# A change to a kernel

A Trainium2 kernel in Tile for eight cores. Each change is traced through the code before it is run; then its result is given, and at the end why.

## The inputs

From the reference program:

~~~python
kernel_name = 'mk_xattn_seq_d1_seqx_r4_dbc7b7'
~~~

The reference program's inputs, by name, type and shape, before any split over the cores:

~~~text
x: bfloat16 [16, 128, 320]
ctx_2048: bfloat16 [16, 128, 512]
L0_xattn_to_q_w: bfloat16 [320, 320]
L0_xattn_to_k_w: bfloat16 [512, 320]
L0_xattn_to_v_w: bfloat16 [512, 320]
L0_xattn_to_k_object_w: bfloat16 [512, 320]
L0_xattn_to_v_object_w: bfloat16 [512, 320]
L0_xattn_to_k_others_w: bfloat16 [512, 320]
L0_xattn_to_v_others_w: bfloat16 [512, 320]
L0_xattn_to_k_ip_w: bfloat16 [512, 320]
L0_xattn_to_v_ip_w: bfloat16 [512, 320]
L0_xattn_to_out_w: bfloat16 [320, 320]
L0_xattn_to_out_b: bfloat16 [320]
~~~

## The kernel

This version passes the check below.

~~~python
import concourse.bass as bass
from concourse import mybir
from concourse.libnrt import (
    PhysicalAddress,
    get_dma_mask_from_physical,
    logical_to_physical_core_id,
)
BF = mybir.dt.bfloat16
F32 = mybir.dt.float32
I32 = mybir.dt.int32
U32 = mybir.dt.uint32
AF = mybir.ActivationFunctionType
ALU = mybir.AluOpType
AX = mybir.AxisListType
ET = mybir.EngineType
ALL = [list(range(8))]
MESH = ("core_a", "core_b", "hbm")
SAFE = 64.0
LO = [0, 77, 120, 124, 128]
SMALL = ["L0_xattn_to_k_object_w", "L0_xattn_to_k_others_w",
         "L0_xattn_to_v_object_w", "L0_xattn_to_v_others_w"]
def _tiles():
    out = []
    for g in (0, 1):
        out.append([[(j, 2 * g + ii, e, 8 * j + 2 * (2 * g + ii) + e, 4 * j + 2 * ii + e)
                     for j in (0, 1) for e in (0, 1)] for ii in (0, 1)])
    out.append([[(2, 2 + ii, e, 16 + 2 * ii + e, 2 * ii + e) for e in (0, 1)] for ii in (0, 1)])
    return out
TILES = _tiles()
def input_shard_spec():
    spec = {"x": (MESH, None, None)}
    for n in SMALL:
        spec[n] = (None, MESH)
    return spec
def kernel(tc, ins, outs):
    nc = tc.nc
    out = outs[0]
    x, ctx = ins["x"], ins["ctx_2048"]
    W = {k: ins["L0_xattn_" + k] for k in
         ("to_q_w", "to_k_w", "to_v_w", "to_k_ip_w", "to_v_ip_w", "to_out_w", "to_out_b")}
    with tc.manual_schedule(), \
            tc.tile_pool(name="c", bufs=1) as cp, tc.tile_pool(name="w", bufs=4) as wp, \
            tc.tile_pool(name="zs", bufs=4, space=bass.MemoryType.PSUM) as zs, \
            tc.tile_pool(name="zo", bufs=2, space=bass.MemoryType.PSUM) as zo, \
            tc.tile_pool(name="zm", bufs=2, space=bass.MemoryType.PSUM) as zm:
        T = lambda name, shape, dt=BF: cp.tile([128] + shape, dt, name=name)
        S = lambda shape, dt=F32: zs.tile([128] + shape, dt, tag="s", name="s")
        O = lambda shape, dt=F32: zo.tile([128] + shape, dt, tag="o", name="o")
        M = lambda shape, dt=F32: zm.tile([128] + shape, dt, tag="m", name="m")
        ctxs = T("ctxs", [512])
        nc.scalar.dma_start(out=ctxs[:], in_=ctx[:, 77:85, :])
        wsm = T("wsm", [4, 4, 40])
        for m, n in enumerate(SMALL):
            [nc.sync, nc.scalar][m % 2].dma_start(out=wsm[:, m], in_=ins[n].rearrange("(p j) d -> p j d", j=4))
        pid = nc.sync.partition_id()
        ct = T("ct", [2, 512])
        nc.sync.dma_start(out=ct[:], in_=ctx[bass.ds(pid * 2, 2), :, :].rearrange("b t c -> t b c"))
        xs = T("xs", [2, 320])
        nc.scalar.dma_start(out=xs[:], in_=x.rearrange("b t c -> t b c"))
        wq = cp.tile([80, 4, 320], BF, name="wq")
        nc.scalar.dma_start(out=wq[:], in_=W["to_q_w"].rearrange("(p j) d -> p j d", j=4))
        wkt, wki, wvt, wvi = [T(n, [4, 320]) for n in ("to_k_w", "to_k_ip_w", "to_v_w", "to_v_ip_w")]
        def loadw(t, name):
            nc.sync.dma_start(out=t[:], in_=W[name].rearrange("(p j) d -> p j d", j=4))
        loadw(wkt, "to_k_w")
        loadw(wki, "to_k_ip_w")
        warm = T("warm", [1], F32)
        nc.gpsimd.memset(warm[:], 0.0)
        pmf = T("pmf", [128], I32)
        nc.gpsimd.iota(pmf[:], [[-1, 128]], base=0, channel_multiplier=1)
        nc.scalar.activation(warm[:], warm[:], AF.Exp)
        wz = T("wz", [512])
        nc.vector.memset(wz[:].bitcast(U32), 0)
        wps = M([512])
        def spin(n, cols=512):
            for _ in range(n):
                nc.tensor.matmul(wps[:, 0:cols], wz[:, 0:128], wz[:, 0:cols], start=True, stop=True)
        kvs = T("kvs", [2, 2, 320])
        nc.vector.memset(kvs[:].rearrange("p a b c -> p (a b c)").bitcast(U32), 0)
        ident = T("ident", [128])
        nc.vector.tensor_scalar(ident[:], pmf[:], 0, None, op0=ALU.is_equal)
        pidx = pmf[:, 0:1]
        pb = T("pb", [2], I32)
        nc.vector.tensor_scalar(pb[:, 0:1], pidx, 4, None, op0=ALU.bitwise_and)
        nc.vector.tensor_scalar(pb[:, 1:2], pidx, 16, None, op0=ALU.bitwise_and)
        msk = T("msk", [4], F32)
        nc.vector.tensor_scalar(msk[:, 0:1], pb[:, 0:1], 0, None, op0=ALU.is_equal)
        nc.vector.tensor_scalar(msk[:, 1:2], pb[:, 0:1], 4, None, op0=ALU.is_equal)
        nc.vector.tensor_scalar(msk[:, 2:3], pb[:, 1:2], 0, None, op0=ALU.is_equal)
        nc.vector.tensor_scalar(msk[:, 3:4], pb[:, 1:2], 16, None, op0=ALU.is_equal)
        cti = T("cti", [4, 2, 128])
        nc.vector.memset(cti[:].rearrange("p a b c -> p (a b c)").bitcast(U32), 0)
        vb = T("vb", [2, 20, 4, 16])
        nc.vector.memset(vb[:].rearrange("p a b c d -> p (a b c d)").bitcast(U32), 0)
        on = T("on", [2, 3, 4, 128])
        nc.gpsimd.memset(on[:, :, 2, :, 64:128], 0.0)
        ot = T("ot", [2, 3, 128])
        nc.gpsimd.memset(ot[64:128, :, 2], 1.0)
        gat = T("gat", [8, 2, 320])
        ctsT = T("ctsT", [4, 128])
        ctT = T("ctT", [4, 2, 77])
        xt = cp.tile([80, 4, 2, 128], BF, name="xt")
        fidx = T("fidx", [128], I32)
        nc.gpsimd.iota(fidx[:], [[1, 128]], base=0, channel_multiplier=0)
        ones = T("ones", [128])
        nc.gpsimd.memset(ones[:], 1.0)
        si = T("si", [6], I32)
        nc.gpsimd.iota(si[:], [[-4, 6]], base=128, channel_multiplier=1)
        negT = T("negT", [2, 128])
        nc.gpsimd.memset(negT[:], 0.0)
        spin(5)
        tp = O([4, 128], BF)
        for j in range(4):
            nc.tensor.transpose(tp[:, j], ctxs[:, j::4], ident[:])
        nc.vector.tensor_copy(ctsT[:], tp[:])
        ge = T("ge", [5], F32)
        for s, lo in enumerate(LO):
            nc.vector.tensor_scalar(ge[:, s:s + 1], pidx, lo, None, op0=ALU.is_ge)
        seg = T("seg", [4], F32)
        nc.vector.tensor_tensor(seg[:], ge[:, 0:4], ge[:, 1:5], op=ALU.subtract)
        segb = T("segb", [4])
        nc.vector.tensor_copy(segb[:], seg[:])
        hp = T("hp", [129], I32)
        nc.vector.tensor_scalar(hp[:, 0:128], fidx[:], 4, None, op0=ALU.logical_shift_right)
        nc.vector.tensor_scalar(hp[:, 128:129], pidx, 4, None, op0=ALU.logical_shift_right)
        hpf = T("hpf", [1], F32)
        nc.vector.tensor_copy(hpf[:], hp[:, 128:129])
        blk = T("blk", [128])
        nc.vector.tensor_scalar(blk[:], hp[:, 0:128], hpf[:], None, op0=ALU.is_equal)
        spin(2)
        sp = O([4, 40])
        for j in range(4):
            nc.tensor.matmul(sp[:], ctsT[:, j], wsm[:, :, j], start=j == 0, stop=j == 3)
        stmp = T("stmp", [2, 40], F32)
        ssb = T("ssb", [2, 40])
        nc.vector.tensor_scalar(stmp[:], sp[:, 0::2], msk[:, 0:1], None, op0=ALU.mult)
        nc.vector.scalar_tensor_tensor(ssb[:], sp[:, 1::2], msk[:, 1:2], stmp[:],
                                       op0=ALU.mult, op1=ALU.add)
        with tc.collective(replica_groups=ALL, shared_outs=[kvs[:]], sems=1) as cc:
            tot = 0
            for w in (0, 1):
                tot += cc.remote_dma_broadcast_einops(
                    kvs[120:128, w].rearrange("q b (R d) -> q b R d", R=8), ssb[:, w],
                    remote_sem=cc.sems[0], rearrange="R (S b q) d -> S q b R d",
                    sizes={"b": 2, "q": 8})
            cc.wait_inc(cc.sems[0], tot, acquire=[kvs[:]])
        nc.vector.tensor_copy(wvt[:, 0, 0:1], ssb[:, 0, 0:1])
        loadw(wvt, "to_v_w")
        loadw(wvi, "to_v_ip_w")
        wo = T("wo", [3, 320])
        for j in (0, 1):
            nc.sync.dma_start(out=wo[64 * j:64 * j + 64, 0:2],
                              in_=W["to_out_w"][128 * j:128 * j + 128].rearrange("(g r) c -> r g c", g=2))
        nc.sync.dma_start(out=wo[0:64, 2], in_=W["to_out_w"][256:320])
        nc.sync.dma_start(out=wo[64:65, 2], in_=W["to_out_b"][:].unsqueeze(0))
        for b in (0, 1):
            xp = S([4, 128], BF)
            for j in range(4):
                nc.tensor.transpose(xp[0:80, j], xs[:, b, j::4], ident[:])
            nc.scalar.copy(xt[:, :, b], xp[0:80])
        spin(1)
        for b in (0, 1):
            tp = S([4, 128], BF)
            for j in range(4):
                nc.tensor.transpose(tp[:, j], ct[:, b, j::4], ident[:])
            nc.vector.tensor_copy(ctT[:, :, b], tp[:, :, 0:77])
            nc.scalar.copy(cti[:, :, b, 77:120], tp[:, :, 85:128])
        qT = T("qT", [3, 2, 128])
        amax = T("amax", [6], F32)
        kT = T("kT", [3, 2, 128])
        ke = [[T("ke%d%d" % (j, e), [2, 128]) for e in (0, 1)] for j in range(3)]
        for j in range(3):
            lo = min(128 * j, 192)
            qp = [O, O, M][j]([2, 128])
            for c in range(4):
                nc.tensor.matmul(qp[:], wq[:, c, lo:lo + 128], xt[:, c], start=c == 0, stop=c == 3)
            nc.scalar.copy(qT[:, j], qp[:])
            nc.vector.tensor_reduce(amax[:, j:j + 1], qT[:, j], axis=AX.XY, op=ALU.max, apply_absolute_value=True)
        sm = T("sm", [6], I32)
        nc.vector.tensor_scalar(sm[:], si[:], 31, None, op0=ALU.bitwise_and)
        ind = T("ind", [6, 128])
        for s in range(4):
            nc.vector.tensor_scalar(ind[:, :, LO[s]:LO[s + 1]],
                                    sm[:].unsqueeze(2).broadcast_to([128, 6, LO[s + 1] - LO[s]]),
                                    s, None, op0=ALU.is_equal)
        kps = [S([2, 128]) for j in range(3)]
        for w, rhs, lo_, hi_ in ((wkt, ctT[:], 0, 77), (wki, cti[:, :, :, 77:120], 77, 120)):
            for j in range(3):
                lo = min(128 * j, 192)
                for c in range(4):
                    nc.tensor.matmul(kps[j][:, :, lo_:hi_], w[:, c, lo:lo + 128], rhs[:, c],
                                     start=c == 0, stop=c == 3)
        for j in range(3):
            lo = min(128 * j, 192)
            for b in (0, 1):
                nc.tensor.matmul(kps[j][:, b, 120:128], kvs[:, 0, b, lo:lo + 128], ident[:, 120:128],
                                 start=True, stop=True)
            nc.scalar.copy(kT[:, j], kps[j][:])
            if j < 2:
                for e in (0, 1):
                    nc.vector.tensor_scalar(ke[j][e][:], kT[:, j], msk[:, 2 + e:3 + e], None, op0=ALU.mult)
        def vproj(s, b, ring, evac):
            m = 77 if s == 0 else 128
            vp = ring([20, 16])
            for c in range(4):
                nc.tensor.matmul(vp[0:m], [ctT, cti][s][:, c, b, 0:m], [wvt, wvi][s][:, c],
                                 start=c == 0, stop=c == 3)
            evac(vb[0:m, b, :, s], vp[0:m])
        steps = [(b, g) for b in (0, 1) for g in range(3)]
        pt, st = {}, {}
        osb = T("osb", [2, 320])
        def scores(n, shift):
            b, g = steps[n]
            st[n] = [S([4, 128]) for ii in (0, 1)]
            for k in range(len(TILES[g][0])):
                for ii in (0, 1):
                    j, i, e, h, slot = TILES[g][ii][k]
                    r = slice(32 * i, 32 * i + 32)
                    nc.tensor.matmul(st[n][ii][:, k], ke[j][e][r, b], qT[r, j, b], start=True, stop=not shift)
                    if shift:
                        nc.tensor.matmul(st[n][ii][:, k], ind[r, 2 * j + e], negT[r, b], start=False, stop=True)
        def expo(n):
            m = len(TILES[steps[n][1]][0])
            if n not in pt:
                pt[n] = wp.tile([128, 2, 4, 128], BF, tag="pt", name="pt")
            for ii in (0, 1):
                nc.scalar.activation(pt[n][:, ii, 0:m], st[n][ii][:, 0:m], AF.Exp, scale=0.25)
        def maxima(b):
            negm = T("negm%d" % b, [4, 8, 4])
            nc.vector.memset(negm[:], 0.0)
            for banks in TILES:
                for heads in banks:
                    sq = S([4, 128])
                    for k, (j, i, e, h, slot) in enumerate(heads):
                        r = slice(32 * i, 32 * i + 32)
                        nc.tensor.matmul(sq[:, k], qT[r, j, b], ke[j][e][r, b], start=True, stop=True)
                    n, i, t = len(heads), heads[0][1], 2 * heads[0][0]
                    for s in range(4):
                        nc.vector.tensor_reduce(negm[:, i, t:t + n, s], sq[:, 0:n, LO[s]:LO[s + 1]],
                                                axis=AX.X, op=ALU.max, negate=True)
            tp = M([128], BF)
            nc.tensor.transpose(tp[:], negm[:].rearrange("p i s t -> p (i s t)"), ident[:])
            nc.vector.tensor_copy(negT[:, b], tp[:])
        def pv(n):
            b, g = steps[n]
            m = 2 * len(TILES[g][0])
            lt = M([8, 4])
            heads = [(ii, k) + TILES[g][ii][k][3:] for ii in (0, 1) for k in range(m // 2)]
            for ii, k, h, slot in heads:
                nc.tensor.matmul(lt[:, slot], pt[n][:, ii, k], segb[:], start=True, stop=True)
            rl = wp.tile([128, 8, 4], F32, tag="rl", name="rl")
            nc.vector.reciprocal(rl[:, 0:m], lt[:, 0:m])
            o = O([8, 4, 16])
            for ii, k, h, slot in heads:
                nc.tensor.matmul(o[:, slot], pt[n][:, ii, k], vb[:, b, h], start=True, stop=True)
            nc.vector.tensor_tensor(
                on[:, b, g, :, 0:16 * m].rearrange("p s (h d) -> p h s d", d=16), o[:, 0:m],
                rl[:, 0:m].unsqueeze(3).broadcast_to([128, m, 4, 16]), op=ALU.mult)
        def comb(n):
            b, g = steps[n]
            op = M([128])
            for s in range(4):
                nc.tensor.matmul(op[:], on[:, b, g, s], ident[:], start=s == 0, stop=s == 3)
            m = 128 if g < 2 else 64
            nc.scalar.copy(ot[0:m, b, g], op[0:m])
        fp = {}
        def proj(b, g):
            if g < 0:
                fp[b] = [S([160]) for c in (0, 1)]
            for c in (0, 1):
                cs = slice(160 * c, 160 * c + 160)
                if g < 0:
                    nc.tensor.matmul(fp[b][c][:], ident[:], xs[:, b, cs], start=True, stop=False)
                    continue
                m = 128 if g < 2 else 65
                nc.tensor.matmul(fp[b][c][:], ot[0:m, b, g], wo[0:m, g, cs], start=False, stop=g == 2)
                if g == 2:
                    [nc.vector.tensor_copy, nc.scalar.copy][c](osb[:, b, cs], fp[b][c][:])
        for b in (0, 1):
            for s in (2, 3):
                nc.gpsimd.tensor_scalar(vb[96:128, b, :, s],
                                        kvs[96:128, 1, b].rearrange("p (h d) -> p h d", d=16),
                                        seg[96:128, s:s + 1], None, op0=ALU.mult)
        vproj(0, 0, O, nc.scalar.copy)
        scores(0, False)
        expo(0)
        nc.vector.tensor_reduce(amax[:, 3:6], kT[:].rearrange("p j b k -> p j (b k)"), axis=AX.X, op=ALU.max,
                                apply_absolute_value=True)
        aprod = T("aprod", [3])
        nc.vector.tensor_tensor(aprod[:], amax[:, 0:3], amax[:, 3:6], op=ALU.mult)
        for e in (0, 1):
            nc.vector.tensor_scalar(ke[2][e][:], kT[:, 2], msk[:, 2 + e:3 + e], None, op0=ALU.mult)
        scores(1, False)
        expo(1)
        vproj(1, 0, O, nc.vector.tensor_copy)
        bnd = M([8])
        nc.tensor.matmul(bnd[:, 0:3], blk[:], aprod[:], start=True, stop=True)
        ok = T("ok", [3])
        nc.vector.tensor_scalar(ok[:], bnd[:, 0:3], 4.0 * SAFE, None, op0=ALU.is_le)
        vproj(0, 1, M, nc.vector.tensor_copy)
        cnt = M([1])
        for j in range(3):
            nc.tensor.matmul(cnt[:], ones[:], ok[:, j:j + 1], start=j == 0, stop=j == 2)
        cnti = T("cnti", [1], I32)
        nc.vector.tensor_copy(cnti[:], cnt[:])
        scores(2, False)
        expo(2)
        pv(0)
        safe = nc.values_load(cnti[0:1, 0:1], engines=(ET.PE, ET.Activation, ET.DVE), min_val=0, max_val=384)
        with tc.If(safe < 384, preferred_fallthrough_block=False):
            for b in (0, 1):
                maxima(b)
            for n in range(3):
                scores(n, True)
                expo(n)
            pv(0)
        scores(3, True)
        expo(3)
        pv(1)
        scores(4, True)
        vproj(1, 1, M, nc.vector.tensor_copy)
        comb(0)
        expo(4)
        pv(2)
        scores(5, True)
        comb(1)
        expo(5)
        pv(3)
        comb(2)
        pv(4)
        for g in range(-1, 3):
            proj(0, g)
        comb(3)
        pv(5)
        proj(1, -1)
        proj(1, 0)
        comb(4)
        proj(1, 1)
        comb(5)
        proj(1, 2)
        with tc.collective(replica_groups=ALL, shared_outs=[gat[:]], sems=4) as cc:
            for arm in tc.SwitchCoreId([ET.Pool], n=128):
                rank = arm.logical % 8
                phys = lambda r: logical_to_physical_core_id(arm.logical - rank + r, arm.node_id_4)
                dst = phys(0)
                pa_ = PhysicalAddress.from_phys(dst, node_id=arm.node_id_4)
                for b in (0, 1):
                    if rank:
                        cc.remote_dma(gat[:, rank, b], osb[:, b], remote_sem=cc.sems[2 * b + rank // 4],
                                      dma_engine_mask=get_dma_mask_from_physical(phys(rank), dst),
                                      pid=pa_.pnc, routing_id=pa_.rid)
                if rank == 0:
                    cc.wait_entry_barrier(synchronizes=[gat[:]])
                    for b in (0, 1):
                        for f, ranks in enumerate((range(1, 4), range(4, 8))):
                            n = sum(bin(get_dma_mask_from_physical(phys(r), dst)).count("1") for r in ranks)
                            cc.wait_inc(cc.sems[2 * b + f], n, acquire=[gat[:, ranks[0]:ranks[-1] + 1, b]])
        ov = out[:, :, :].rearrange("(r b) t c -> b t r c", b=2)
        with tc.If(pid == 0):
            for b in (0, 1):
                nc.sync.dma_start(out=ov[b][:, 0], in_=osb[:, b])
                for lo, hi in ((1, 4), (4, 8)):
                    nc.sync.dma_start(out=ov[b][:, lo:hi], in_=gat[:, lo:hi, b])
~~~

## The check

Each version is built for the chip and then run in the instruction-level simulator with its race detector on. The run must end, and the outputs must be finite and agree with the reference within bounds. A version can fail by a data race, a semaphore race, a deadlock, NaN or inf, wrong values, a read of memory that it has not written, or a refusal by the build. The simulator fills memory that was never written with NaN and refuses most reads of bytes that still belong to an earlier tile. Tile gives a tile its slot at its first write; tiles of one tag take their slots in the order in which the code first writes them, while other ready work may be reordered; a deadlock over slots is found when the kernel is built. The race detector takes semaphore waits and drains, with what follows from them, as order. Queue order serves between TensorE's matmuls and transposes, except in the row-tile case below; on another engine it does not order a compute instruction's write after an earlier compute instruction's read, whatever the distance. It also counts as data races, when nothing orders them, two engines on one PSUM bank and 32-partition quadrant, reads included; two matmuls from different row tiles of one tiling mode into one bank and quadrant; and two Pool instructions in which different Q7 cores both read or both write the same 16 partitions, the cores being counted from each operand's start partition. A wait on an engine's compute instruction covers its earlier compute instructions. Most reads of SBUF or PSUM bytes last written under another tensor's name are refused, padding included.

## Change 1, to the kernel above

~~~diff
--- before.py
+++ after.py
@@ -199,19 +199,24 @@
             if j < 2:
                 for e in (0, 1):
                     nc.vector.tensor_scalar(ke[j][e][:], kT[:, j], msk[:, 2 + e:3 + e], None, op0=ALU.mult)
+        vp = {}
         def vproj(s, b, ring, evac):
             m = 77 if s == 0 else 128
-            vp = ring([20, 16])
+            vp[s, b] = ring([20, 16])
             for c in range(4):
-                nc.tensor.matmul(vp[0:m], [ctT, cti][s][:, c, b, 0:m], [wvt, wvi][s][:, c],
+                nc.tensor.matmul(vp[s, b][0:m], [ctT, cti][s][:, c, b, 0:m], [wvt, wvi][s][:, c],
                                  start=c == 0, stop=c == 3)
-            evac(vb[0:m, b, :, s], vp[0:m])
+            if evac is not None:
+                vevac(s, b, evac)
+        def vevac(s, b, evac):
+            m = 77 if s == 0 else 128
+            evac(vb[0:m, b, :, s], vp[s, b][0:m])
         steps = [(b, g) for b in (0, 1) for g in range(3)]
         pt, st = {}, {}
         osb = T("osb", [2, 320])
-        def scores(n, shift):
+        def scores(n, shift, ring=S):
             b, g = steps[n]
-            st[n] = [S([4, 128]) for ii in (0, 1)]
+            st[n] = [ring([4, 128]) for ii in (0, 1)]
             for k in range(len(TILES[g][0])):
                 for ii in (0, 1):
                     j, i, e, h, slot = TILES[g][ii][k]
@@ -230,7 +235,7 @@
             nc.vector.memset(negm[:], 0.0)
             for banks in TILES:
                 for heads in banks:
-                    sq = S([4, 128])
+                    sq = M([4, 128])
                     for k, (j, i, e, h, slot) in enumerate(heads):
                         r = slice(32 * i, 32 * i + 32)
                         nc.tensor.matmul(sq[:, k], qT[r, j, b], ke[j][e][r, b], start=True, stop=True)
@@ -288,32 +293,33 @@
                                 apply_absolute_value=True)
         aprod = T("aprod", [3])
         nc.vector.tensor_tensor(aprod[:], amax[:, 0:3], amax[:, 3:6], op=ALU.mult)
-        for e in (0, 1):
-            nc.vector.tensor_scalar(ke[2][e][:], kT[:, 2], msk[:, 2 + e:3 + e], None, op0=ALU.mult)
         scores(1, False)
         expo(1)
-        vproj(1, 0, O, nc.vector.tensor_copy)
         bnd = M([8])
         nc.tensor.matmul(bnd[:, 0:3], blk[:], aprod[:], start=True, stop=True)
         ok = T("ok", [3])
         nc.vector.tensor_scalar(ok[:], bnd[:, 0:3], 4.0 * SAFE, None, op0=ALU.is_le)
-        vproj(0, 1, M, nc.vector.tensor_copy)
+        vproj(1, 0, O, None)
         cnt = M([1])
         for j in range(3):
             nc.tensor.matmul(cnt[:], ones[:], ok[:, j:j + 1], start=j == 0, stop=j == 2)
         cnti = T("cnti", [1], I32)
         nc.vector.tensor_copy(cnti[:], cnt[:])
-        scores(2, False)
-        expo(2)
-        pv(0)
+        for e in (0, 1):
+            nc.vector.tensor_scalar(ke[2][e][:], kT[:, 2], msk[:, 2 + e:3 + e], None, op0=ALU.mult)
+        vproj(0, 1, O, None)
         safe = nc.values_load(cnti[0:1, 0:1], engines=(ET.PE, ET.Activation, ET.DVE), min_val=0, max_val=384)
         with tc.If(safe < 384, preferred_fallthrough_block=False):
             for b in (0, 1):
                 maxima(b)
-            for n in range(3):
-                scores(n, True)
+            for n in (0, 1):
+                scores(n, True, M)
                 expo(n)
-            pv(0)
+        vevac(1, 0, nc.vector.tensor_copy)
+        scores(2, True)
+        expo(2)
+        pv(0)
+        vevac(0, 1, nc.vector.tensor_copy)
         scores(3, True)
         expo(3)
         pv(1)
~~~

### Trace

1. The diff, in order.
 - `vproj` stores its PSUM tile in a dict `vp[s, b]`. The copy into `vb` becomes `vevac`, which `vproj` skips when `evac` is None.
 - `scores` gains `ring=S`.
 - `maxima`: `sq` moves from tag "s" to tag "m".
 - The two `ke[2][e]` masks move from before `scores(1, False)` to after `cnti`.
 - `vproj(1, 0)` moves after `ok`, on ring O, with no evacuation. `vproj(0, 1)` moves after the masks, from ring M to O, with no evacuation.
 - `scores(2, False)`, `expo(2)` and the first `pv(0)` are removed.
 - Inside the If, `scores` runs for n = 0, 1 on ring M, and `pv(0)` leaves.
 - After the If come `vevac(1, 0)`, `scores(2, True)`, `expo(2)`, `pv(0)`, `vevac(0, 1)`.

2. Names. `vp[s, b] = ring([20, 16])` is a subscript store on an outer dict, so no local binding shadows it. `vevac` is defined before the first call, `vproj(0, 0, O, nc.scalar.copy)`. `vevac` recomputes m: 77 for s = 0, 128 for s = 1, as `vproj` does. The later `vproj(1, 1, M, nc.vector.tensor_copy)` passes a non-None evac and copies at once. Closed by `if evac is not None: vevac(s, b, evac)`.

3. Tag "o", 2 slots. First writes run: `tp`, `sp`, `qp` for j = 0 and 1, vp[0,0], vp[1,0], vp[0,1], then `o` of pv(0). vp[0,0] is freed by its ScalarE copy before the If. vp[1,0] and vp[0,1] then hold both slots through the If. Does anything in the If ask for tag "o"? `maxima` takes M, `scores(n, True, M)` takes M, and `expo` takes no PSUM tile. None does. After it, `o = O([8, 4, 16])` in pv(0) needs one slot, and `vevac(1, 0, nc.vector.tensor_copy)` stands earlier and frees vp[1,0]. pv(1)'s `o` can use the slot freed by `vevac(0, 1, ...)` or by pv(0)'s multiply, both earlier on VectorE. No cycle.

4. Tag "m", 2 slots. Order: wps (last written by `spin(1)`), qp for j = 2, bnd, cnt, then in the If for each b six `sq` and one `tp`, then two tiles each for scores(0) and scores(1); after it lt of pv(0), and so on. bnd is released by the `ok` compare and cnt by the `cnti` copy, both on VectorE before `values_load`. With both slots free, the first `sq` takes one and the second the other. The third waits for the four `tensor_reduce` of the first, which need only that `sq`'s matmuls. Each later one repeats this, and `tp` follows the sixth.

5. Does scores(0) with two M tiles wedge on `tp`? After maxima(1) the slots hold the last `sq` and `tp`. st[0][0] takes the sq slot once reduced, and st[0][1] waits for `nc.vector.tensor_copy(negT[:, b], tp[:])`. That copy depends on the transpose, which precedes on TensorE. The shift matmul on st[0][0] needs negT[:, 0], written by the copy for b = 0. Then scores(1)'s two tiles wait for the two activations of the shifted `expo(0)`, already issued to ScalarE, which need only scores(0). No wait points forward. After the If, `lt` in pv(0) needs a slot that shifted `expo(1)` frees. Closed.

6. Tag "s", 4 slots. scores(0) and scores(1) before the If take four slots as the three kps tiles are freed by the `kT` copies. In the If, `st[n]` is rebound to M tiles, but the S tiles' only readers, the first `expo(0)` and `expo(1)`, were issued earlier. scores(2) after the If reuses the slots that the first `expo(0)` released, and scores(3) those of `expo(1)`. The If no longer writes tag "s", so there is less to wait for.

7. PSUM banks and row tiles. The Trainium skill's PSUM page says that two TensorE writes from different row tiles of one tiling mode into one bank and quadrant collide when nothing orders them. Could an M tile mix row tiles? In `scores` one bank ii holds one i: g = 0, ii = 0 gives i = 0 for all four (j, e); g = 1, ii = 1 gives i = 3; g = 2 gives i = 2 or 3. In `maxima` each `heads` list again has one i. The shift matmul uses the same `r`. Successive tiles in one slot with different i are separated by the VectorE or ScalarE read that releases the earlier tile. Full-row matmuls (cnt, lt, transposes) are likewise separated. Two engines on one bank through different tiles would require two live tiles in one slot, which the slots exclude.

8. Accumulation. For each k, the start matmul is followed directly by the shift matmul on the same columns, before the next k's start clears the bank's bits. A finished column is not accumulated into again, so clearing bits leaves its data. Ring M changes nothing in that sequence. vp[1,0] and vp[0,1] each finish their four-matmul group in their own bank before the If, so nothing there clears them.

9. Moved `ke[2]`. Who reads it before the new position? scores(0) and scores(1) walk TILES[0] and TILES[1], j in (0, 1), so neither reads ke[2]. `maxima` reads it through TILES[2], and scores(2) after the If. Both follow the two masks. Closed by `steps[n]` giving g = 0 and 1.

10. scores(2, True) on both branches. It reads `ind` and `negT[r, b]` with b = 0. `nc.gpsimd.memset(negT[:], 0.0)` writes negT whole, and the loop over LO from 0 to 128 fills `ind`, so nothing unwritten is read. In the safe case the shift adds zero, equal to the removed scores(2, False). In the unsafe case maxima(0) and maxima(1) have filled negT, so the result equals the old in-branch scores(2, True).

11. pt tiles. pt[0] and pt[1] get slots at the unshifted expo before the If, and the `if n not in pt` test keeps the same tiles inside it. pt[2] is first written after the If, outside any branch, so its write is unconditional. Four slots hold pt[0] to pt[3]. pt[4] waits for pv(0) and pt[5] for pv(1), each earlier. The If rewrites pt[0] with no reader between, and both writes are ScalarE activations of one function; no PE read is pending on the first values. Does pv(0) see the right ones? It runs after the If and reads whichever write came last, with Tile tracking the dependency.

12. `vb` before pv(0). It reads vb[:, 0, h] with all four s. s = 0 comes from the vproj(0,0) ScalarE copy, s = 1 from `vevac(1, 0)` just before, s = 2 and 3 from the first memset plus the Pool writes on partitions 96:128. s = 0 of b = 1, by `vevac(0, 1)`, is first read in pv(3), much later, and s = 1 of b = 1 by vproj(1,1) before it too. All three reads of `on`, `segb` and `rl` stay as they were; with pv(0) run once, `on[:, 0, 0]` is written before comb(0).

13. Engines in the If: PE, ScalarE and VectorE, matching the `engines=` tuple of `values_load`. VectorE and ScalarE reads of PSUM are legal; no Pool instruction touches the moved tiles. The copy from vp has a single PSUM input and writes bf16 to SBUF. No SBUF tile is added.

14. Weighing. The riskiest access is pv(0)'s `o` while two O tiles are carried across the If; it is closed by `vevac(1, 0, nc.vector.tensor_copy)` standing before `pv(0)`. The next riskiest, the paired M tiles behind `tp`, closes on the negT copy. Both branches give the values of the earlier code. What remains is the handling of live PSUM tiles over a branch, which the printed lines do not contradict. The forecast is that the version passes.

Verdict before the run: it passes the check (chance of passing: 87 in 100).

### Result

The version passed the check.

## Why change 1 passed

A near version deadlocked:

~~~text
concourse.bass_interp.DeadlockException: Deadlock detected!
Tile m_456 (needed by I-403, BassTileConditionalBlock from kernel.py::312) is waiting for a slot of tag 'm' (without tag= or offset=, a tile's tag is its name) of pool 'zm' (bufs=2); only 1 of that tag's slots is held (by m_386), but this control-flow block can't start until as many are free as its body uses.
If the tiles on a line above must be live at the same time, raise bufs= for their tag or give some of them another tag.
Core 0, ins I-554, InstTensorCopy from kernel.py::213 deadlocked waiting for instruction I-403, BassTileConditionalBlock from kernel.py::312 to start in instruction I-554
[cut]
~~~

From that version to this one:

~~~diff
--- before.py
+++ after.py
@@ -215,7 +215,7 @@
         pt, st = {}, {}
         osb = T("osb", [2, 320])
-        def scores(n, shift):
+        def scores(n, shift, ring=S):
             b, g = steps[n]
-            st[n] = [S([4, 128]) for ii in (0, 1)]
+            st[n] = [ring([4, 128]) for ii in (0, 1)]
             for k in range(len(TILES[g][0])):
                 for ii in (0, 1):
@@ -236,5 +236,5 @@
             for banks in TILES:
                 for heads in banks:
-                    sq = S([4, 128])
+                    sq = M([4, 128])
                     for k, (j, i, e, h, slot) in enumerate(heads):
                         r = slice(32 * i, 32 * i + 32)
@@ -308,5 +308,5 @@
         for e in (0, 1):
             nc.vector.tensor_scalar(ke[2][e][:], kT[:, 2], msk[:, 2 + e:3 + e], None, op0=ALU.mult)
-        vproj(0, 1, M, None)
+        vproj(0, 1, O, None)
         safe = nc.values_load(cnti[0:1, 0:1], engines=(ET.PE, ET.Activation, ET.DVE), min_val=0, max_val=384)
         with tc.If(safe < 384, preferred_fallthrough_block=False):
@@ -314,5 +314,5 @@
                 maxima(b)
             for n in (0, 1):
-                scores(n, True)
+                scores(n, True, M)
                 expo(n)
         vevac(1, 0, nc.vector.tensor_copy)
~~~

The change carries two unevacuated tiles, `vp[1, 0]` and `vp[0, 1]`, across the If; their copies come only at `vevac(1, 0, ...)` and `vevac(0, 1, ...)` after it. The easiest break was a tag that is both carried and used in the body. The message states the rule: a control-flow block "can't start until as many are free as its body uses". Here, of the PSUM tags, the body takes only "m" (`sq = M([4, 128])`, `tp`, `scores(n, True, M)`), while both carried tiles are on tag "o" through `vproj(1, 0, O, None)` and `vproj(0, 1, O, None)`. `bnd` and `cnt` are released by `ok` and `cnti` before the block, so both "m" slots come free.

The near version had `vproj(0, 1, M, None)`. Its tile, likely the `m_386` of the message, kept one "m" slot until a copy placed after the If. The body already used "m" there: two `tp`, one per `maxima` call, each live with no other "m" tile of the body. One free slot would serve them in turn, yet the block waited, and the tensor copy I-554 waited for the block. The ring `O` in that one line breaks the cycle. The moves of `sq` and `scores` to M take the body off tag "s"; what they alone change is not run.

On a chip. No chip run of this version is shown, and a pass in the simulator leaves that open.

The trace in hindsight. The forecast was right. Step 3 decided it, by finding nothing in the body that asks for tag "o"; step 4 supplies the release of `bnd` and `cnt`. Both argue slot by slot, without the message's rule that the block must find its slots free before it starts; their facts satisfy that rule too.

The pass settles the doubt of step 14 about live PSUM tiles over a branch, for this layout.

To carry over. When a PSUM tile's evacuation is moved past an If, check that the block's body takes no more slots of that tile's tag than are free while the tile is held, since the whole block waits for them before it starts.
